# A change to a kernel

A Trainium2 kernel in raw Bass. Each change is traced through the code before it is run; then its result is given, and at the end why.

## The inputs

From the reference program:

~~~python
kernel_name = 'mk_adaln_d1_jaxref_r4_1a3681'
~~~

The reference program's inputs, by name, type and shape:

~~~text
L0_attn_x: float32 [1, 4096, 256]
L0_attn_Wq: float32 [16, 16, 16]
L0_attn_Wp: float32 [256, 256]
L0_attn_bp: float32 [256]
L0_ffn_ln_gamma: float32 [256]
L0_ffn_ln_beta: float32 [256]
L0_ffn_fc1_q: int32 [256, 1024]
L0_ffn_fc1_scales: float32 [2, 1024]
L0_ffn_fc1_bias: float32 [1024]
L0_ffn_fc2_q: int32 [1024, 256]
L0_ffn_fc2_scales: float32 [8, 256]
L0_ffn_fc2_bias: float32 [256]
L0_c: float32 [1, 256]
L0_wmod: float32 [256, 1536]
~~~

## The kernel

This version passes the check below. Parts that the changes do not touch are left out, as marked.

~~~python
from contextlib import ExitStack
import concourse.bass as bass
from concourse import mybir
F32, F16, BF16, I32 = mybir.dt.float32, mybir.dt.float16, mybir.dt.bfloat16, mybir.dt.int32
ALU = mybir.AluOpType
ACT = mybir.ActivationFunctionType
AX = mybir.AxisListType
P = 128
BANK = 512
N, D = 4096, 256
H, E = 16, 16
F = 1024
EPS = 1e-5
TILES = N // P
HALF = N // 2
DC = D // P
FT = F // P
GT = BANK // P
G = N // BANK
# ... lines 20 to 22 left out
KAPPA = float(1 << KAPPA_BITS)
REACH = 120.0
Q_HEADS = 4
Q_GROUPS = H // Q_HEADS
# ... lines 27 to 33 stand in the diff
RSQRT_STEPS = 12
ROUNDS = -(-GROUPS * PAIRS // S_RING)
FIRST = [-(-gg * PAIRS // S_RING) for gg in range(GROUPS + 1)]
TURN_ATT, PROJECT, TURN_Z2, UP, DOWN, PIECES = 0, 2, 6, 8, 24, 40
PARTS = [(0, 2), (2, 4)]
def places(gg):
    length = FIRST[gg + 1] - FIRST[gg]
    ahead = S_RING * FIRST[gg] - gg * PAIRS
    rounds = [1] + list(range(4 if ahead == 2 else 3, length, 2))
    return rounds if length == 22 else rounds[:-1]
def units(gg):
    spans, done = [], 0
    for r in range(FIRST[gg + 1] - FIRST[gg]):
# ... lines 47 to 50 left out
def plan():
    pieces, tanhs, hiddens = {}, {}, {}
    for c in range(1, G):
        free = [FIRST[c * Q_GROUPS + g] + r for g in range(Q_GROUPS) for r in places(c * Q_GROUPS + g)]
        normed = FIRST[c * Q_GROUPS] + 20
        free = free[:TURN_Z2] + [at for at in free[TURN_Z2:] if at > normed]
        more, s = PIECES - len(free), 0
        for at in range(FIRST[c * Q_GROUPS], FIRST[(c + 1) * Q_GROUPS]):
            extra = at in tanhs and at not in free and more > 0
            if at in free or extra:
                pieces[at] = (c - 1, s)
                if UP <= s < DOWN and (s - UP) % DC == DC - 1:
                    tanhs[at + 1] = hiddens[at + 2] = (c - 1, (s - UP) // DC)
                s, more = s + 1, more - extra
# ... lines 65 to 70 stand in the diff
class Scope:
    def __init__(self, ctx, nc, stage):
        self.nc, self.stage, self.stack = nc, stage, ctx.enter_context(ExitStack())
    def take(self, name, words):
        return self.stack.enter_context(self.nc.sbuf_tensor(f"{self.stage}_{name}", [P, words], F32))[:, :]
    def banks(self, name, n):
        return self.stack.enter_context(self.nc.psum_tensor(f"{self.stage}_{name}", [P, n, BANK], F32))[:, :, :]
    def close(self):
        self.stack.close()
def wait(eng, semaphore, value):
    if value > 0:
        eng.wait_ge(semaphore, value)
def keep_running(pe, bank, operand, times):
    for _ in range(times):
        pe.matmul(bank, operand, operand, start=True, stop=True)
def rsqrt_guess(dve, y, v, work, step, n):
    shifted, v_eps = work[:, 0, :], work[:, 2, :]
    k = n * RSQRT_STEPS
    dve.tensor_scalar(v_eps, v, EPS, None, ALU.add).then_inc(step, 1)
    dve.wait_ge(step, k + 1)
    dve.tensor_scalar(shifted.bitcast(I32), v_eps.bitcast(I32), 1, None, ALU.logical_shift_right).then_inc(step, 1)
    dve.wait_ge(step, k + 2)
    dve.tensor_scalar(y.bitcast(I32), shifted.bitcast(I32), -1.0, float(0x5F3759DF), ALU.mult, ALU.add).then_inc(step, 1)
def rsqrt_steps(dve, y, work, step, n, steps):
    square, v_eps = work[:, 1, :], work[:, 2, :]
    k = n * RSQRT_STEPS
    for i in steps:
# ... lines 98 to 102 left out
        dve.scalar_tensor_tensor(out=y, in0=square, scalar=1.5, in1=y, op0=ALU.add, op1=ALU.mult).then_inc(step, 1)
# ... lines 104 to 107 left out
def adaln_layer(nc, x, wq_t, wp_t, bp, gamma, beta, fc1_q, fc1_s, fc1_b, fc2_q, fc2_s, fc2_b,
                c_in, wmod, eye, out):
    ctx = ExitStack()
    def sb(name, shape, dt=F32):
        return ctx.enter_context(nc.sbuf_tensor(name, shape, dt))
    def sem(name):
        return ctx.enter_context(nc.semaphore(name))
    with ctx:
        parts_dram = nc.dram_tensor("parts_dram", [2, D, N], F16, kind="Internal").ap()
        shift_dram = nc.dram_tensor("shift_dram", [2, H, N], F16, kind="Internal").ap()
        ident = sb("ident", [P, P])
        values = sb("values", [P, TILES, H, E1])
        keys = sb("keys", [P, K_RING, Q_HEADS, K_STEPS * P], F16)
        asks = sb("asks", [P, H, BANK], F16)
        w1 = sb("w1", [P, DC, F])
        w2 = sb("w2", [P, FT, D])
        wp = sb("wp", [P, DC, D])
        mod = sb("mod", [P, 4, D])
        mod_col = sb("mod_col", [P, 4])
        bp_ga = sb("bp_ga", [P, D])
        b2_gb = sb("b2_gb", [P, D])
        gamma_col = sb("gamma_col", [P, DC])
        beta_col = sb("beta_col", [P, DC])
# ... lines 131 to 143 stand in the diff
        wmod_sb = a.take("wmod_sb", DC * 6 * D).rearrange("p (k m) -> p k m", k=DC)
        x_flat = a.take("x_in", TILES * D)
        x_in = x_flat.rearrange("p (t d) -> p t d", d=D)
        z_tok = a.take("z_tok", 2 * GT * D).rearrange("p (r t d) -> p r t d", r=2, t=GT)
        h_feat = a.take("h_feat", 2 * DC * BANK).rearrange("p (r k n) -> p r k n", r=2, k=DC)
        q_parts = a.take("q_parts", 2 * DC * BANK).bitcast(F16).rearrange("p (r s n) -> p r s n", r=2, s=2)
        squares = a.take("squares", DC * BANK // 2).bitcast(BF16).rearrange("p (k n) -> p k n", k=DC)
        by_head = a.take("by_head", DC * 32 // 2).bitcast(BF16).rearrange("p (k h) -> p k h", k=DC)
        head_of = a.take("head_of", DC * 32).rearrange("p (k h) -> p k h", k=DC)
        kappa = a.take("kappa", Q_HEADS * K_STEPS * P // 2).bitcast(F16)
# ... lines 154 to 167 left out
        gain_bits = a.take("gain_bits", 3).bitcast(I32)
        root = a.take("root", 2 * BANK).rearrange("p (b n) -> p b n", b=2)
        shift = a.take("shift", 2 * BANK).rearrange("p (b n) -> p b n", b=2)
# ... lines 171 to 182 left out
        const_in, wq_in, head_ready, diag_ready = sem("const_in"), sem("wq_in"), sem("head_ready"), sem("diag_ready")
        c_loaded, mod_in, weights_in = sem("c_loaded"), [sem("mod_in0"), sem("mod_in1")], sem("weights_in")
        x_loaded = [sem(f"x_loaded{g}") for g in range(G)]
        kappa_set, kappa_in, ones_set, head_step = sem("kappa_set"), sem("kappa_in"), sem("ones_set"), sem("head_step")
        c_exp, c_step, wide_ready, mod_mm, mod_copied = sem("c_exp"), sem("c_step"), sem("wide_ready"), sem("mod_mm"), sem("mod_copied")
        col_mm, col_ready, mod_step, w_step = sem("col_mm"), sem("col_ready"), sem("mod_step"), sem("w_step")
        bound_step, bound_mm, gain_step, gains_ready = sem("bound_step"), sem("bound_mm"), sem("gain_step"), sem("gains_ready")
        stats_done, moments_done, rstd_done, z_ready = sem("stats_done"), sem("moments_done"), sem("rstd_done"), sem("z_ready")
        z_turned, h_ready, q_feat_mm, q_tok_mm = sem("z_turned"), sem("h_ready"), sem("q_feat_mm"), sem("q_tok_mm")
        part_hi, part_lo = sem("part_hi"), sem("part_lo")
        parts_stored = [sem("parts_stored0"), sem("parts_stored1")]
        v_copied, sq_ready, norm_mm = sem("v_copied"), sem("sq_ready"), sem("norm_mm")
        top_step, top_turned, top_bc, fits_ready, scale_ready, root_done = (sem(n) for n in (
            "top_step", "top_turned", "top_bc", "fits_ready", "scale_ready", "root_done"))
        shift_ready, hi_ready, shift_split, shift_stored, shift0_in = (sem(n) for n in (
            "shift_ready", "hi_ready", "shift_split", "shift_stored", "shift0_in"))
        k_in, q_in = [sem(f"k_in{r}") for r in range(K_RING)], [sem(f"q_in{g}") for g in range(Q_GROUPS)]
        max_stacks, row_scores, head_max, max_turned = sem("max_stacks"), sem("row_scores"), sem("head_max"), sem("max_turned")
        half_free = [sem("half_free0"), sem("half_free1")]
# ... lines 202 to 206 left out
        def load_keys(eng, part, half):
            group, quarter = divmod(part, 4)
            head, slot = (group % Q_GROUPS) * Q_HEADS, part % K_RING
            first = half * HALF + quarter * K_STEPS * P
# ... lines 211 to 220 left out
        def load_asks(eng, c, group):
            heads = slice(group * Q_HEADS, (group + 1) * Q_HEADS)
            of_head = parts_dram[:, heads.start * E:heads.stop * E, c * BANK:(c + 1) * BANK].rearrange("s (h e) n -> s e h n", e=E)
            for b in range(2):
                rows = asks[64 * b:64 * b + 64, heads, :]
                eng.dma_start(rows[0:E], of_head[0]).then_inc(q_in[group], 16)
                eng.dma_start(rows[E:2 * E], of_head[1]).then_inc(q_in[group], 16)
                eng.dma_start(rows[2 * E:3 * E], of_head[0]).then_inc(q_in[group], 16)
                eng.dma_start(rows[3 * E:3 * E + KEEP], of_head[1, 0:KEEP]).then_inc(q_in[group], 16)
        def load_shifts(eng, c, group):
            heads = slice(group * Q_HEADS, (group + 1) * Q_HEADS)
            for b in range(2):
                eng.dma_start(asks[64 * b + 62:64 * b + 64, heads, :],
                              shift_dram[:, heads, c * BANK:(c + 1) * BANK]).then_inc(q_in[group], 16)
# ... lines 235 to 248 left out
        with nc.Block() as block:
            @block.sync
            def _(sp):
                sp.dma_start(silu_c[:, 0, :], c_in).then_inc(c_loaded, 16)
                for g in range(2):
                    sp.dma_start(x_in[:, GT * g:GT * g + GT, :], x_v[:, GT * g:GT * g + GT, :]).then_inc(x_loaded[g], 16)
                sp.dma_start(wq_rows, wq_t.rearrange("(k r) d e -> (r d) k e", k=DC)).then_inc(wq_in, 16)
                for g in range(2, G):
                    sp.dma_start(x_in[:, GT * g:GT * g + GT, :], x_v[:, GT * g:GT * g + GT, :]).then_inc(x_loaded[g], 16)
                sp.wait_ge(kappa_set, 1)
                for b in range(2):
                    for slot in range(K_RING):
                        sp.dma_start(keys[64 * b + 62:64 * b + 64, slot, :, :],
                                     kappa[0:2, :].rearrange("p (h n) -> p h n", h=Q_HEADS)).then_inc(kappa_in, 16)
                def stored(g):
                    sp.wait_ge(parts_stored[g % 2], (g // 2 + 1) * 16 * DC)
                for g in range(G):
                    sp.wait_ge(part_lo, g + 1)
                    for k in range(DC):
                        sp.dma_start(parts_dram[:, k * P:(k + 1) * P, g * BANK:(g + 1) * BANK].rearrange("s p n -> p s n"),
                                     q_parts[:, g % 2, :, k * BANK:(k + 1) * BANK]).then_inc(parts_stored[g % 2], 16)
                    if g == 1:
                        stored(0)
                        load_asks(sp, 0, 0)
                    if g >= 2:
                        stored(g - 1)
                        if g <= 4:
                            load_keys(sp, g - 2, 0)
                        else:
                            load_keys(sp, g - 5, 1)
                load_keys(sp, 3, 0)
                sp.wait_ge(fits_ready, 1)
                with sp.If(sp.value_load(fits[0:1, 0:1], min_val=0, max_val=1) == 0):
                    stored(G - 2)
                    stored(G - 1)
                    load_fall(sp, 0, 0)
                    sp.wait_ge(max_stacks, FILL_MAX)
                    load_fall(sp, 1, 1)
                    with sp.Fori(2, H) as h:
                        sp.wait_ge(row_scores, (h - 1) * (2 * TILES) + 1)
                        load_fall(sp, h, h % 2)
                    sp.wait_ge(max_stacks, FILL_MAX * H)
                sp.wait_ge(shift_split, 1)
                first_shifts(sp, 0)
                stored(G - 1)
                load_keys(sp, 3, 1)
                stored(G - 2)
            @block.gpsimd
            def _(pool):
                pool.memset(ones, 1.0).then_inc(c_step, 1)
                pool.memset(values[:, :, :, E:E1], 1.0).then_inc(ones_set, 1)
                pool.wait_ge(ones_set, 1)
            @block.scalar
            def _(act):
                wmod_v = wmod.rearrange("(k p) m -> p k m", p=P)
                act.dma_start(ident[:, :], eye).then_inc(const_in, 16)
                act.dma_start(wmod_sb[:, :, 0:2 * D], wmod_v[:, :, 0:2 * D]).then_inc(mod_in[0], 16)
                act.wait_ge(c_loaded, 16)
                act.activation(silu_c[:, 1, :], silu_c[:, 0, :], ACT.Exp, scale=-1.0).then_inc(c_exp, 1)
                def to_features(g):
                    act.wait_ge(z_turned, g + 1)
                    wait(act, q_tok_mm, g - 1)
                    for k in range(DC):
                        last = act.activation(h_feat[:, g % 2, k, :], ps_turn[:, k, :], ACT.Identity,
                                              bias=mod_col[:, k:k + 1], scale=mod_col[:, 2 + k:3 + k])
                    last.then_inc(h_ready, 1)
                act.dma_start(wmod_sb[:, :, 2 * D:], wmod_v[:, :, 2 * D:]).then_inc(mod_in[1], 16)
                act.wait_ge(col_ready, 2)
                to_features(0)
                act.wait_ge(gains_ready, 1)
                for g in range(G):
                    act.wait_ge(q_feat_mm, g + 1)
                    wait(act, parts_stored[g % 2], (g // 2) * (16 * DC))
                    act.activation(q_parts[:, g % 2, 0, :], ps_qf.rearrange("p k n -> p (k n)"), ACT.Copy, scale=double_gain)\
                       .then_inc(part_hi, 1)
                    if g + 1 < G:
                        to_features(g + 1)
                    act.wait_ge(part_hi, g + 1)
                    wait(act, norm_mm, g)
                    act.activation(squares.rearrange("p k n -> p (k n)"), q_parts[:, g % 2, 0, :], ACT.Square).then_inc(sq_ready, 1)
                    act.wait_ge(q_tok_mm, g + 1)
                    act.activation(values[:, g * GT:(g + 1) * GT, :, 0:E],
                                   ps_qt.rearrange("p b (t h e) -> p (b t) h e", h=H, e=E), ACT.Copy).then_inc(v_copied, 1)
                act.wait_ge(scale_ready, 1)
                for b in range(2):
                    act.activation(root[:, b, :], ps_norm[:, b, :], ACT.Sqrt, scale=top_scale).then_inc(root_done, 1)
                for i in range(2):
                    act.wait_ge(mod_mm, i + 1)
                    act.activation(mod[:, 2 * i:2 * i + 2, :], ps_qf[:, i, :].rearrange("p (s d) -> p s d", s=2), ACT.Copy).then_inc(mod_copied, 1)
                act.wait_ge(shift_split, 1)
                first_shifts(act, 1)
                act.activation(silu_c[:, 2, :], silu_c[:, 0, :], ACT.Exp)
            @block.tensor
            def _(pe):
# ... lines 343 to 350 left out
                def turn(g):
                    pe.wait_ge(z_ready, g + 1)
                    wait(pe, h_ready, g)
# ... lines 354 to 371 left out
                for g in range(G):
                    pe.wait_ge(h_ready, g + 1)
                    wait(pe, part_lo, g)
# ... lines 375 to 383 left out
                    pe.wait_ge(gains_ready, 1) if g == 0 else pe.wait_ge(v_copied, g)
# ... lines 385 to 428 left out
            def _(dve):
# ... lines 430 to 442 left out
                def normalise(g):
                    wait(dve, z_turned, g - 1)
# ... lines 445 to 449 left out
                def split(g):
                    dve.wait_ge(part_hi, g + 1)
                    dve.scalar_tensor_tensor(out=q_parts[:, g % 2, 1, :], in0=ps_qf.rearrange("p k n -> p (k n)"), scalar=double_gain,
                                             in1=q_parts[:, g % 2, 0, :], op0=ALU.mult, op1=ALU.subtract).then_inc(part_lo, 1)
# ... lines 454 to 459 left out
                dve.tensor_scalar(silu_c[:, 2, :], silu_c[:, 1, :], 1.0, None, ALU.add).then_inc(c_step, 1)
# ... lines 461 to 466 left out
                dve.tensor_reduce(in_head, ident[:, :].rearrange("p (h e) -> p h e", e=E), AX.X, ALU.add).then_inc(head_ready, 1)
# ... lines 468 to 473 left out
                dve.tensor_scalar(mod_col[:, 2:4], ps_col[:, 2:4], 1.0, None, ALU.add).then_inc(col_ready, 1)
# ... lines 475 to 486 left out
                dve.scalar_tensor_tensor(out=bound[:, 1, :], in0=bound[:, 0, :], scalar=16.0, in1=bound[:, 1, :],
                                         op0=ALU.mult, op1=ALU.add).then_inc(bound_step, 1)
# ... lines 489 to 504 left out
                dve.tensor_scalar(gain_bits[:, 2:3], most.bitcast(I32), 23, None, ALU.logical_shift_right).then_inc(gain_step, 1)
                dve.wait_ge(gain_step, 3)
                dve.tensor_scalar(gain_bits[:, 0:1], gain_bits[:, 2:3], -1.0, 265.0, ALU.mult, ALU.add)
                dve.tensor_scalar(gain_bits[:, 1:2], gain_bits[:, 2:3], 2.0, -147.0, ALU.mult, ALU.add).then_inc(gain_step, 1)
# ... lines 509 to 514 stand in the diff
                later = {0: (4,), 1: (5, 6, 7)}
                for g in range(G):
                    if g > 0 and g + 1 < G:
                        normalise(g + 1)
# ... lines 519 to 539 left out
                dve.tensor_scalar(fits[0:1, :], peak[0:1, :], exp_scale[0:1, :], 4.0 * REACH, ALU.mult, ALU.is_le).then_inc(fits_ready, 1)
# ... lines 541 to 560 left out
                for b in range(2):
                    dve.wait_ge(root_done, b + 1)
                    dve.scalar_tensor_tensor(out=shift[:, b, :], in0=ps_norm[:, b, :], scalar=0.5 / KAPPA, in1=root[:, b, :],
                                             op0=ALU.mult, op1=ALU.add).then_inc(shift_ready, 1)
# ... lines 565 to 567 left out
                    dve.tensor_tensor(shift_parts[:, 1, b, :], shift[:, b, :], shift_parts[:, 0, b, :], ALU.subtract).then_inc(shift_split, 1)
        a.close()
        a = Scope(ctx, nc, "attend")
        probs = a.take("probs", P_RING * 2 * BANK).rearrange("p (s n) -> p s n", n=BANK)
        def tok(name):
# ... lines 573 to 579 stand in the diff
        inverse = a.take("inverse", GT * Q_HEADS).rearrange("p (t h) -> p t h", t=GT)
        st2 = a.take("st2", GT * 6).rearrange("p (t s) -> p t s", t=GT)
        mo2 = a.take("mo2", 2 * GT * 2).rearrange("p (r t s) -> p r t s", r=2, t=GT)
# ... lines 583 to 591 stand in the diff
             "xn_in", "xb_ready", "att_turned", "af_ready", "proj_mm", "x1_ready", "n_stats", "n_mom", "n_rstd", "z1_ready",
             "scaled", "hid_ready", "base_step", "z2_ready", "z2_turned", "fi_ready", "up_mm", "half_ready", "tanh_done",
             "hidden_ready", "down_mm", "y_ready", "y_stored", "tail_turned", "tail_in", "tail_up", "tail_hidden", "tail_down", "tail_base"))
        z2 = z1
        ps_scores = a.banks("scores", 2 * S_RING)
        ps_sums, ps_out = a.banks("sums", 1)[:, 0, :], a.banks("out", 1)[:, 0, :]
        projected = [ps_scores[:, 0, 0:D], ps_scores[:, 3, 0:D], ps_out[:, 0:D], ps_out[:, D:2 * D]]
        summed = [ps_scores[:, 5, :]] + [ps_scores[:, 3, :]] * (len(PARTS) - 2) + [ps_out]
        def wide(v):
            return v.unsqueeze(1).broadcast_to([P, GT, D])
# ... lines 602 to 607 stand in the diff
        def load_x(eng, o):
            eng.dma_start(x_now, x_v[:, o * GT:(o + 1) * GT, :]).then_inc(xn_in, 16)
        def store_y(eng, o, lo, hi):
            eng.dma_start(out_v[:, o * GT + lo:o * GT + hi, :], base[:, lo:hi, :]).then_inc(y_stored, 16)
        with nc.Block() as block:
            @block.sync
            def _(sp):
                for part in range(2):
                    for q in range(4):
                        sp.dma_start(shift_dram[part].rearrange("h (b q n) -> q h b n", b=2, q=4)[q],
                                     shift_parts[32 * q:32 * q + H, part, :, :]).then_inc(shift_stored, 16)
                for group in range(1, Q_GROUPS):
                    load_asks(sp, 0, group)
                sp.dma_start(w1_int, fc1_q.rearrange("(k p) f -> p k f", p=P)).then_inc(weights_in, 16)
                sp.dma_start(w2_int, fc2_q.rearrange("(k p) f -> p k f", p=P)).then_inc(weights_in, 16)
                sp.dma_start(wp[:, :, :], wp_t.rearrange("(k p) f -> p k f", p=P)).then_inc(weights_in, 16)
                sp.dma_start(w1_scale, fc1_s.partition_broadcast(P)).then_inc(weights_in, 16)
                sp.dma_start(w2_scale, fc2_s.partition_broadcast(P)).then_inc(weights_in, 16)
                sp.dma_start(bp_ga[:, :], bp.partition_broadcast(P)).then_inc(weights_in, 16)
                sp.dma_start(b2_gb[:, :], fc2_b.partition_broadcast(P)).then_inc(weights_in, 16)
                sp.dma_start(gamma_col[:, :], gamma).then_inc(weights_in, 16)
                sp.dma_start(beta_col[:, :], beta).then_inc(weights_in, 16)
                sp.dma_start(b1_col[:, :], fc1_b).then_inc(weights_in, 16)
                load_x(sp, 0)
                sp.wait_ge(shift_stored, 16 * 8)
                for part in range(4 * GROUPS):
                    sp.wait_ge(scores_ready, K_PAIRS * (part + 1))
                    if part + K_RING < 4 * GROUPS:
                        load_keys(sp, part + K_RING, 0)
                        load_keys(sp, part + K_RING, 1)
                    c, within = divmod(part, 4 * Q_GROUPS)
                    if within % 4 == 3 and c + 1 < G:
                        load_asks(sp, c + 1, within // 4)
                        load_shifts(sp, c + 1, within // 4)
                    if within == 0 and c > 1:
                        sp.wait_ge(y_ready, 2 * (c - 2) + 2)
                        store_y(sp, c - 2, 2, GT)
                    if within == 8 and c > 0:
                        sp.wait_ge(x1_ready, 2 * c)
                        load_x(sp, c)
                    if within == 14 and c > 0:
                        sp.wait_ge(y_ready, 2 * (c - 1) + 1)
                        store_y(sp, c - 1, 0, 2)
                sp.wait_ge(y_ready, 2 * (G - 2) + 2)
                store_y(sp, G - 2, 2, GT)
                for part, (lo, hi) in enumerate(PARTS):
# ... lines 654 to 659 stand in the diff
                act.reg_load(scale, exp_scale[0:1, 0:1].bitcast(I32))
                def tanh(o, f):
                    act.wait_ge(half_ready, FT * o + f + 1)
                    wait(act, hidden_ready, FT * o + f - 1)
                    act.activation(half_tanh[:, f % 2, :], half_in[:, f % 2, :], ACT.Tanh).then_inc(tanh_done, 1)
                for at in range(ROUNDS):
                    n = S_RING * at
# ... lines 667 to 677 stand in the diff
                    for k in range(DC):
                        act.activation(ffn_in[:, k, cols], ps_scores[:, 4, k * width:(k + 1) * width], ACT.Identity,
                                       bias=beta_col[:, k:k + 1], scale=gamma_col[:, k:k + 1]).then_inc(tail_in, 1)
                    for f in range(FT):
                        act.wait_ge(tail_up, FT * part + f + 1)
                        act.activation(hidden[:, f, cols], ps_scores[:, f % 3, 0:width], ACT.Silu, bias=b1_col[:, f:f + 1]).then_inc(tail_hidden, 1)
            @block.tensor
            def _(pe):
                pe.wait_ge(kappa_in, 16 * 8)
                pe.wait_ge(shift0_in, 16 * 4)
                def scores(n):
                    gg, p = divmod(n, PAIRS)
                    i = n % S_RING
                    c, group = divmod(gg, Q_GROUPS)
                    j, hq = divmod(p, Q_HEADS)
                    part = n // K_PAIRS
                    if n % K_PAIRS == 0:
                        pe.wait_ge(k_in[part % K_RING], FILL_K * (part // K_RING + 1))
                    if p == 0:
                        pe.wait_ge(q_in[group], FILL_Q + (FILL_Q + FILL_SHIFT) * c)
                    if n >= S_RING:
                        pe.wait_ge(copied, n // S_RING) if i == 2 else pe.wait_ge(exps_done, exps_with(n - S_RING))
                    for b in range(2):
                        rows, col = slice(64 * b, 64 * b + 64), (j % K_STEPS) * P
                        last = pe.matmul(ps_scores[:, 2 * i + b, :], keys[rows, part % K_RING, hq, col:col + P],
                                         asks[rows, group * Q_HEADS + hq, :], start=True, stop=True)
                    last.then_inc(scores_ready, 1)
                def weigh(gg, unit):
                    j, b = divmod(unit, 2)
# ... lines 707 to 713 stand in the diff
                    if b == 1:
                        last.then_inc(steps_done, 1)
                def by_columns(to, held, moved, start, stop):
# ... lines 717 to 719 left out
                def turn(bank, source):
                    for t in range(GT):
                        for q in range(4):
                            last = pe.matmul(bank[32 * q:32 * q + 32, t * P:(t + 1) * P],
# ... lines 724 to 728 left out
                def turn_att(o, k, bank):
                    turn(bank, lambda t: att[:, t, k * P:(k + 1) * P]).then_inc(att_turned, 1)
                def project(t, to, ks=range(DC)):
                    for k in ks:
                        last = by_columns(to, att_feat[:, k, t * P:(t + 1) * P], wp[:, k, :], k == 0, k == DC - 1)
                    if DC - 1 in ks:
                        last.then_inc(proj_mm, 1)
                def turn_z2(k, bank):
                    turn(bank, lambda t: z2[:, t, k * P:(k + 1) * P]).then_inc(z2_turned, 1)
                def up(f, k, bank):
                    last = by_columns(bank, w1[:, k, f * P:(f + 1) * P], ffn_in[:, k, :], k == 0, k == DC - 1)
# ... lines 740 to 745 left out
                def out_piece(o, s):
                    if TURN_ATT <= s < TURN_ATT + DC:
                        k = s - TURN_ATT
                        if k == 0:
                            wait(pe, y_ready, 2 * o)
                            pe.wait_ge(group_done, Q_GROUPS * o + 2)
                        else:
                            pe.wait_ge(af_ready, 2 * o + 1)
                            pe.wait_ge(group_done, Q_GROUPS * o + 4)
# ... lines 755 to 767 left out
                    elif UP <= s < UP + DC * FT:
                        f, k = divmod(s - UP, DC)
# ... lines 770 to 775 left out
                    elif DOWN <= s < DOWN + GT * FT // 2:
                        t, pair = divmod(s - DOWN, FT // 2)
                        if s == DOWN:
                            pe.wait_ge(half_ready, FT * o + FT)
                        if t == 0:
                            pe.wait_ge(hidden_ready, FT * o + 2 * pair + 2)
                        elif t == 2 and pair == 0:
# ... lines 783 to 793 stand in the diff
                        if r == 1 and gg > 0:
                            turn_sums(gg - 1)
                        for unit in range(begin, end):
                            weigh(gg, unit)
                        if at in PIECE_IN:
                            out_piece(*PIECE_IN[at])
                o = G - 1
                pe.wait_ge(copied, ROUNDS - 1)
                pe.wait_ge(group_done, Q_GROUPS * o + 2)
                turn_att(o, 0, ps_scores[:, 4, :])
                for unit in range(units(GROUPS - 1)[-1][1], 2 * STEPS):
                    weigh(GROUPS - 1, unit)
# ... lines 806 to 809 left out
                turn_sums(GROUPS - 1)
                pe.wait_ge(group_done, GROUPS)
                turn_att(o, 1, ps_scores[:, 5, :])
# ... lines 813 to 816 left out
                keep_running(pe, ps_scores[:, 1, 0:P], ident[:, :], 40)
                for part, (lo, hi) in enumerate(PARTS):
                    cols, width = slice(lo * P, hi * P), (hi - lo) * P
                    pe.wait_ge(z2_ready, o + part + 1)
                    wait(pe, tail_in, DC * part)
                    for k in range(DC):
                        for t in range(lo, hi):
# ... lines 824 to 827 left out
                    for f in range(FT):
                        wait(pe, tail_hidden, FT * part + f - 2)
# ... lines 830 to 833 left out
                    for t in range(lo, hi):
                        for f in range(FT):
                            if t == lo:
                                pe.wait_ge(tail_hidden, FT * part + f + 1)
                            last = by_columns(summed[part][:, (t - lo) * D:(t - lo + 1) * D],
                                              hidden[:, f, t * P:(t + 1) * P], w2[:, f, :], f == 0, f == FT - 1)
                    last.then_inc(tail_down, 1)
            @block.vector
            def _(dve):
# ... lines 843 to 845 left out
                def divide(gg):
                    c, group = divmod(gg, Q_GROUPS)
                    turned = ps_sums.rearrange("p (t h e) -> p t h e", t=GT, h=Q_HEADS)
                    dve.wait_ge(sums_turned, gg + 1)
                    dve.reciprocal(inverse, turned[:, :, :, E]).then_inc(inverse_ready, 1)
                    dve.wait_ge(inverse_ready, gg + 1)
                    if c > 0 and group == 0:
                        dve.wait_ge(att_turned, 2 * c)
                    cols = slice(group * Q_HEADS * E, (group + 1) * Q_HEADS * E)
                    dve.tensor_tensor(att[:, :, cols].rearrange("p t (h e) -> p t h e", h=Q_HEADS), turned[:, :, :, 0:E],
                                      inverse.unsqueeze(3).broadcast_to([P, GT, Q_HEADS, E]), ALU.mult).then_inc(group_done, 1)
                def take_att(o, k, bank):
                    dve.wait_ge(att_turned, 2 * o + k + 1)
                    dve.tensor_copy(att_feat[:, k, :], bank).then_inc(af_ready, 1)
                def residual(o, b, bank):
                    dve.wait_ge(proj_mm, GT * o + 2 * b + 2)
                    if b == 0:
                        dve.wait_ge(xb_ready, o + 1)
# ... lines 864 to 873 stand in the diff
                def base_of(o, i):
                    if i == 0:
                        wait(dve, y_stored, 32 * o)
                        if o == 0:
                            dve.wait_ge(shift_stored, 16 * 8)
                        dve.tensor_tensor(base, hid, wide(mod[:, 3, :]), ALU.mult).then_inc(base_step, 1)
                    else:
                        dve.wait_ge(base_step, 3 * o + i)
                        dve.tensor_tensor(base, base, [wide(b2_gb[:, :]), x1][i - 1], ALU.add).then_inc(base_step, 1)
# ... lines 883 to 897 left out
                def modulate(o, half):
                    tiles = range(2 * half, 2 * half + 2)
                    dve.wait_ge(n_rstd, (2 * o + 1) * RSQRT_STEPS)
                    wait(dve, base_step, 3 * o)
# ... lines 902 to 910 left out
                def second_norm(o):
                    dve.wait_ge(n_rstd, (2 * o + 2) * RSQRT_STEPS)
                    wait(dve, z2_turned, 2 * o)
# ... lines 914 to 916 left out
                def norms(o, r):
                    if r == 8:
                        dve.wait_ge(x1_ready, 2 * o + 1)
                        wait(dve, n_mom, 2 * o)
# ... lines 921 to 940 left out
                def take_z2(o, k, bank):
                    dve.wait_ge(z2_turned, 2 * o + k + 1)
                    dve.tensor_scalar(ffn_in[:, k, :], bank, gamma_col[:, k:k + 1], beta_col[:, k:k + 1],
                                      ALU.mult, ALU.add).then_inc(fi_ready, 1)
                def take_up(o, f):
                    dve.wait_ge(up_mm, FT * o + f + 1)
                    dve.tensor_scalar(half_in[:, f % 2, :], ps_out, b1_col[:, f:f + 1], 0.5, ALU.add, ALU.mult).then_inc(half_ready, 1)
                def finish_hidden(o, f):
                    dve.wait_ge(tanh_done, FT * o + f + 1)
                    dve.scalar_tensor_tensor(out=hidden[:, f, :], in0=half_tanh[:, f % 2, :], scalar=1.0, in1=half_in[:, f % 2, :],
                                             op0=ALU.add, op1=ALU.mult).then_inc(hidden_ready, 1)
                def finish_y(o, b, bank):
                    dve.wait_ge(down_mm, GT * o + 2 * b + 2)
                    dve.wait_ge(base_step, 3 * o + 3)
                    dve.tensor_tensor(base[:, 2 * b:2 * b + 2, :], bank.rearrange("p (t d) -> p t d", d=D),
                                      base[:, 2 * b:2 * b + 2, :], ALU.add).then_inc(y_ready, 1)
# ... lines 957 to 970 left out
                def modulation(part):
# ... lines 972 to 975 left out
                    elif part == 1:
                        dve.wait_ge(mod_step, 2)
                        dve.tensor_scalar(sign, sign, -1.0, None, ALU.add).then_inc(mod_step, 1)
                        dve.tensor_tensor(negated, negated, gates, ALU.max).then_inc(mod_step, 1)
                    elif part == 2:
                        dve.wait_ge(mod_step, 4)
                        dve.scalar_tensor_tensor(out=gates, in0=negated, scalar=0.25, in1=sign, op0=ALU.max, op1=ALU.mult).then_inc(mod_step, 1)
                        dve.tensor_scalar(mod[:, 2, :], mod[:, 2, :], 1.0, None, ALU.add).then_inc(mod_step, 1)
# ... lines 984 to 987 left out
                def weights(part):
# ... lines 989 to 995 left out
                    elif part in (2, 3):
                        k = part - 2
                        dve.scalar_tensor_tensor(out=w1[:, k, :], in0=w1_int[:, k, :], scalar=-128.0, in1=w1_scale[:, k, :],
                                                 op0=ALU.add, op1=ALU.mult).then_inc(w_step, 1)
                    elif part in (4, 5):
                        rows = slice((part - 4) * FT // 2, (part - 3) * FT // 2)
                        dve.scalar_tensor_tensor(out=w2[:, rows, :], in0=w2_int[:, rows, :], scalar=-128.0, in1=w2_scale[:, rows, :],
                                                 op0=ALU.add, op1=ALU.mult).then_inc(w_step, 1)
                    else:
# ... lines 1005 to 1016 stand in the diff
                            divide(gg - 1)
                        if at in HIDDEN_IN:
                            finish_hidden(*HIDDEN_IN[at])
                        if at in PIECE_IN:
                            after_piece(*PIECE_IN[at])
                        if c > 0 and group == 0:
                            norms(c - 1, r)
                        if c > 0 and group == 2 and r in (14, 16, 18):
# ... lines 1025 to 1029 left out
                        if (group, r) == (3, 12):
                            add_bias(c)
                o = G - 1
                take_att(o, 0, ps_scores[:, 4, :])
                copy_sums(GROUPS - 1)
                divide(GROUPS - 1)
                take_att(o, 1, ps_scores[:, 5, :])
                def wide_part(v, part):
                    lo, hi = PARTS[part]
                    return v.unsqueeze(1).broadcast_to([P, hi - lo, D])
                def stats_of_part(src, part, r):
                    n = 2 * o + 2 * part + r
                    lo, hi = PARTS[part]
                    for t in range(lo, hi):
# ... lines 1044 to 1058 left out
                for part, (lo, hi) in enumerate(PARTS):
                    tiles = slice(lo, hi)
                    dve.wait_ge(proj_mm, GT * o + hi)
# ... lines 1062 to 1070 left out
                    dve.tensor_tensor(hid[:, tiles, :], hid[:, tiles, :], wide_part(mod[:, 1, :], part), ALU.add).then_inc(hid_ready, 1)
# ... lines 1072 to 1075 left out
                for part, (lo, hi) in enumerate(PARTS):
# ... lines 1077 to 1079 left out
                    dve.tensor_tensor(base[:, tiles, :], base[:, tiles, :], wide_part(b2_gb[:, :], part), ALU.add).then_inc(tail_base, 1)
                    dve.wait_ge(tail_base, 3 * part + 2)
                    dve.tensor_tensor(base[:, tiles, :], base[:, tiles, :], x1[:, tiles, :], ALU.add).then_inc(tail_base, 1)
                    dve.wait_ge(tail_base, 3 * part + 3)
                    dve.wait_ge(tail_down, part + 1)
                    dve.tensor_tensor(base[:, tiles, :], summed[part][:, 0:(hi - lo) * D].rearrange("p (t d) -> p t d", d=D),
                                      base[:, tiles, :], ALU.add).then_inc(y_ready, 1)
# ... lines 1087 to 1104 left out
~~~

## The check

Each version is built for the chip and then run in the instruction-level simulator with its race detector on. The run must end, and the outputs must be finite and agree with the reference within bounds. A version can fail by a data race, a semaphore race, a deadlock, NaN or inf, wrong values, a read of memory that it has not written, or a refusal by the build. The simulator fills memory that was never written with NaN and refuses most reads of bytes that still belong to an earlier tile.

## Change 1, to the kernel above

~~~diff
--- before.py
+++ after.py
@@ -27,7 +27,8 @@
 GROUPS = G * Q_GROUPS
 STEPS = TILES // 2
 PAIRS = STEPS * Q_HEADS
-S_RING, P_RING, K_RING = 3, 12, 4
+S_RING, P_RING, K_RING = 3, 15, 4
+BEHIND = 1
 K_STEPS = STEPS // 4
 K_PAIRS = K_STEPS * Q_HEADS
 FILL_K, FILL_Q, FILL_SHIFT = 16 * 8, 16 * 8, 16 * 2
@@ -65,6 +66,21 @@
         assert s == PIECES
     return pieces, tanhs, hiddens
 PIECE_IN, TANH_IN, HIDDEN_IN = plan()
+SPARE = 160
+DIRECT = 2 * BANK - SPARE
+LOG2E = 1.4426950408889634
+LOWEST = -118.0
+ROUNDER = 1.5 * 2.0 ** 23
+CURVE = ((0.7988556027412415, 13.09467887878418), (5.044106960296631, 7.979714870452881))
+LEAD_BITS = float((127 - 7) * 2 ** 23 + 1887232)
+def has_spare(at):
+    gg = max(g for g in range(GROUPS) if FIRST[g] <= max(at - BEHIND, 0))
+    c, group = divmod(gg, Q_GROUPS)
+    r = at - BEHIND - FIRST[gg]
+    return at % 2 == 0 and at + 1 < ROUNDS and not (c > 0 and group == 0 and 7 <= r <= 20)
+SPARE_ROUNDS = [at for at in range(ROUNDS) if has_spare(at)]
+def spares_to(n):
+    return sum(S_RING * at + 2 <= n for at in SPARE_ROUNDS)
 def exps_with(n):
     at, i = divmod(n, S_RING)
     return 2 * at + 1 + i // 2
@@ -131,13 +147,13 @@
         b1_col = sb("b1_col", [P, FT])
         hidden = sb("hidden", [P, FT, BANK])
         z1 = sb("z1", [P, GT, D])
-        gains = sb("gains", [P, 2])
+        gains = sb("gains", [P, 3])
         hidden_flat = hidden[:, :, :].rearrange("p f n -> p (f n)")
         w1_scale = hidden_flat[:, 0:DC * F].rearrange("p (k f) -> p k f", k=DC)
         w2_scale = hidden_flat[:, DC * F:DC * F + FT * D].rearrange("p (k f) -> p k f", k=FT)
         sign, negated = z1[:, 0:2, :], z1[:, 2:4, :]
         w1_int, w2_int = w1[:, :, :].bitcast(I32), w2[:, :, :].bitcast(I32)
-        double_gain, exp_scale = gains[:, 0:1], gains[:, 1:2]
+        double_gain, exp_scale, exp2_scale = gains[:, 0:1], gains[:, 1:2], gains[:, 2:3]
         base = sb("base", [P, GT, D])[:, :, :]
         shift_parts = base.rearrange("p t d -> p (t d)").bitcast(F16).rearrange("p (s b n) -> p s b n", s=2, b=2)
         a = Scope(ctx, nc, "start")
@@ -509,6 +525,7 @@
                 dve.wait_ge(gain_step, 4)
                 dve.tensor_scalar(gains[:, 0:2].bitcast(I32), gain_bits[:, 0:2], 23, None, ALU.logical_shift_left).then_inc(gains_ready, 1)
                 dve.wait_ge(gains_ready, 1)
+                dve.tensor_scalar(exp2_scale, exp_scale, LOG2E, None, ALU.mult).then_inc(gains_ready, 1)
                 stats_of(2)
                 stats_of(3)
                 rstd_of(2, 4, 1)
@@ -573,7 +590,8 @@
             return a.take(name, GT * D).rearrange("p (t d) -> p t d", t=GT)
         att, x_now, x1, hid = tok("att"), tok("x_now"), tok("x1"), tok("hid")
         att_feat = a.take("att_feat", DC * BANK).rearrange("p (k n) -> p k n", k=DC)
-        ffn_in = a.take("ffn_in", DC * BANK).rearrange("p (k n) -> p k n", k=DC)
+        ffn_in = att_feat
+        spare = a.take("spare", 3 * SPARE).rearrange("p (s n) -> p s n", s=3)
         half_in = a.take("half_in", 2 * BANK).rearrange("p (r n) -> p r n", r=2)
         half_tanh = a.take("half_tanh", 2 * BANK).rearrange("p (r n) -> p r n", r=2)
         sums_sb = a.take("sums_sb", BANK)
@@ -583,9 +601,9 @@
         rs2 = a.take("rs2", 2 * GT).rearrange("p (r t) -> p r t", r=2)
         rsqrt_work2 = a.take("rsqrt_work2", 3 * GT).rearrange("p (s t) -> p s t", s=3)
         (sums_cleared, scores_ready, copied, exps_done, steps_done, sums_copied, sums_turned, inverse_ready,
-         group_done) = (sem(n) for n in (
+         group_done, spare_in, spare_done) = (sem(n) for n in (
              "sums_cleared", "scores_ready", "copied", "exps_done", "steps_done", "sums_copied", "sums_turned",
-             "inverse_ready", "group_done"))
+             "inverse_ready", "group_done", "spare_in", "spare_done"))
         (xn_in, xb_ready, att_turned, af_ready, proj_mm, x1_ready, n_stats, n_mom, n_rstd, z1_ready, scaled, hid_ready,
          base_step, z2_ready, z2_turned, fi_ready, up_mm, half_ready, tanh_done, hidden_ready, down_mm, y_ready, y_stored,
          tail_turned, tail_in, tail_up, tail_hidden, tail_down, tail_base) = (sem(n) for n in (
@@ -602,6 +620,9 @@
         def place(n, pairs=1):
             first = 2 * (n % P_RING)
             return probs[:, first:first + 2 * pairs, :]
+        def flat(n, lo, hi):
+            first = 2 * (n % P_RING)
+            return probs[:, first:first + 2, :].rearrange("p s n -> p (s n)")[:, lo:hi]
         def place_free(eng, n):
             if n >= P_RING:
                 eng.wait_ge(steps_done, (n - P_RING) // Q_HEADS + 1)
@@ -654,6 +675,23 @@
                     sp.wait_ge(y_ready, 2 * (G - 1) + part + 1)
                     store_y(sp, G - 1, lo, hi)
                 sp.wait_ge(y_stored, 16 * (2 * (G - 1) + len(PARTS)))
+            @block.gpsimd
+            def _(pool):
+                whole, first, second = (spare[:, i, :] for i in range(3))
+                for k, at in enumerate(SPARE_ROUNDS):
+                    cols = flat(S_RING * at + 2, DIRECT, 2 * BANK)
+                    pool.wait_ge(spare_in, k + 1)
+                    pool.tensor_scalar(whole, cols, 1.0, ROUNDER, ALU.mult, ALU.add)
+                    pool.tensor_scalar(whole, whole, -ROUNDER, 1.0, ALU.add, ALU.mult)
+                    pool.tensor_tensor(second, cols, whole, ALU.subtract)
+                    pool.tensor_scalar(whole.bitcast(I32), whole, 2.0 ** 23, LEAD_BITS, ALU.mult, ALU.add)
+                    pool.tensor_tensor(cols, second, second, ALU.mult)
+                    pool.tensor_scalar(first, second, CURVE[0][0], CURVE[0][1], ALU.mult, ALU.add)
+                    pool.tensor_scalar(second, second, CURVE[1][0], CURVE[1][1], ALU.mult, ALU.add)
+                    pool.tensor_tensor(first, first, cols, ALU.add)
+                    pool.tensor_tensor(second, second, cols, ALU.add)
+                    pool.tensor_tensor(first, first, second, ALU.mult)
+                    pool.tensor_tensor(cols, first, whole, ALU.mult).then_inc(spare_done, 1)
             @block.scalar
             def _(act):
                 scale = ctx.enter_context(act.register("exp_scale"))
@@ -667,11 +705,12 @@
                     act.wait_ge(scores_ready, n + 2)
                     place_free(act, n + 1)
                     act.activation(place(n, 2), ps_scores[:, 0:4, :], ACT.Exp, scale=scale).then_inc(exps_done, 1)
-                    if at in TANH_IN:
-                        tanh(*TANH_IN[at])
+                    if at - BEHIND in TANH_IN:
+                        tanh(*TANH_IN[at - BEHIND])
                     if at + 1 < ROUNDS:
                         act.wait_ge(copied, at + 1)
-                        act.activation(place(n + 2), place(n + 2), ACT.Exp, scale=scale).then_inc(exps_done, 1)
+                        cols = flat(n + 2, 0, DIRECT if at in SPARE_ROUNDS else 2 * BANK)
+                        act.activation(cols, cols, ACT.Exp, scale=scale).then_inc(exps_done, 1)
                 for part, (lo, hi) in enumerate(PARTS):
                     cols, width = slice(lo * P, hi * P), (hi - lo) * P
                     act.wait_ge(tail_turned, part + 1)
@@ -707,7 +746,10 @@
                     if unit == 0:
                         pe.wait_ge(sums_cleared, 1) if gg == 0 else pe.wait_ge(group_done, gg)
                     if b == 0:
-                        pe.wait_ge(exps_done, exps_with(gg * PAIRS + Q_HEADS * j + Q_HEADS - 1))
+                        last_pair = gg * PAIRS + Q_HEADS * j + Q_HEADS - 1
+                        pe.wait_ge(exps_done, exps_with(last_pair))
+                        if spares_to(last_pair) > spares_to(last_pair - Q_HEADS):
+                            pe.wait_ge(spare_done, spares_to(last_pair))
                     for hq in range(Q_HEADS):
                         last = pe.matmul(ps_sums[32 * hq:32 * hq + E1, :], values[:, j + STEPS * b, (gg % Q_GROUPS) * Q_HEADS + hq, :],
                                          place(gg * PAIRS + Q_HEADS * j + hq)[:, b, :], start=(unit == 0), stop=(unit == 2 * STEPS - 1))
@@ -783,11 +825,15 @@
                             pe.wait_ge(y_ready, 2 * o + 1)
                         for f in (2 * pair, 2 * pair + 1):
                             down(t, f, ps_out[:, (t % 2) * D:(t % 2 + 1) * D])
+                def scores_of(at):
+                    for n in range(S_RING * at, min(S_RING * at + S_RING, GROUPS * PAIRS)):
+                        scores(n)
+                for at in range(BEHIND):
+                    scores_of(at)
                 for gg in range(GROUPS):
                     for r, (begin, end) in enumerate(units(gg)):
                         at = FIRST[gg] + r
-                        for n in range(S_RING * at, min(S_RING * at + S_RING, GROUPS * PAIRS)):
-                            scores(n)
+                        scores_of(at + BEHIND)
                         if r == 0 and gg > 0:
                             for unit in range(units(gg - 1)[-1][1], 2 * STEPS):
                                 weigh(gg - 1, unit)
@@ -864,10 +910,19 @@
                         wait(dve, base_step, 3 * o)
                     dve.tensor_tensor(x1[:, 2 * b:2 * b + 2, :], bank.rearrange("p (t d) -> p t d", d=D),
                                       x_now[:, 2 * b:2 * b + 2, :], ALU.add).then_inc(x1_ready, 1)
-                def copy_scores(n):
+                def copy_scores(at):
+                    if at + 1 >= ROUNDS:
+                        return
+                    n = S_RING * at + 2
+                    bank = ps_scores[:, 4:6, :].rearrange("p s n -> p (s n)")
                     dve.wait_ge(scores_ready, n + 1)
                     place_free(dve, n)
-                    dve.tensor_copy(place(n), ps_scores[:, 4:6, :]).then_inc(copied, 1)
+                    if at in SPARE_ROUNDS:
+                        dve.tensor_scalar(flat(n, DIRECT, 2 * BANK), bank[:, DIRECT:2 * BANK], exp2_scale, LOWEST,
+                                          ALU.mult, ALU.max).then_inc(spare_in, 1)
+                        dve.tensor_copy(flat(n, 0, DIRECT), bank[:, 0:DIRECT]).then_inc(copied, 1)
+                    else:
+                        dve.tensor_copy(flat(n, 0, 2 * BANK), bank).then_inc(copied, 1)
                 def add_bias(o):
                     dve.wait_ge(xn_in, 16 * (o + 1))
                     dve.tensor_tensor(x_now, x_now, wide(bp_ga[:, :]), ALU.add).then_inc(xb_ready, 1)
@@ -1005,12 +1060,13 @@
                         dve.wait_ge(w_step, [8, 12][part - 6])
                         for k in range((part - 6) * FT // 2, (part - 5) * FT // 2):
                             dve.tensor_tensor(w2[:, k, :], w2[:, k, :], sign[:, 0, :], ALU.mult).then_inc(w_step, 1)
+                for at in range(BEHIND):
+                    copy_scores(at)
                 for gg in range(GROUPS):
                     c, group = divmod(gg, Q_GROUPS)
                     for r in range(FIRST[gg + 1] - FIRST[gg]):
                         at = FIRST[gg] + r
-                        if at + 1 < ROUNDS:
-                            copy_scores(S_RING * at + 2)
+                        copy_scores(at + BEHIND)
                         if r == 0 and gg > 0:
                             copy_sums(gg - 1)
                         if r == 1 and gg > 0:
~~~

### Trace

1. The hunks in order.
 - Constants: P_RING 12 to 15, BEHIND = 1.
 - New SPARE = 160, DIRECT = 864, curve constants, `has_spare`, `SPARE_ROUNDS`, `spares_to`.
 - `gains` grows to [P, 3]; new `exp2_scale` view.
 - One DVE op writes `exp2_scale` and adds a second increment to `gains_ready`.
 - `ffn_in = att_feat` becomes an alias; new `spare` tile of 480 words.
 - New semaphores `spare_in`, `spare_done`; new helper `flat`.
 - New Pool block, eleven ops per spare round on `spare` and the last 160 columns of a probs slot.
 - ScalarE: `tanh` moved a round later; the second Exp covers only 864 columns in spare rounds.
 - PE: `weigh` waits on `spare_done`; scores run one round ahead.
 - DVE: `copy_scores` takes a round, splits the copy, and runs one round ahead.

2. Space. Probs grows by 3*2*512*4 = 12288 bytes per partition. `ffn_in` gives back 2*512*4 = 4096, `spare` takes 1920, `gains` 4. The net is +10116 bytes. The total cannot be formed in full, since E1 and several start tiles are unseen, and the attend scope competes with the start scope. Known pieces: STEPS = 16, K_STEPS = 4, values 32*16*17*4 = 34816, keys 4*4*512*2 = 16384, asks 16384, w1 8192, w2 8192, wp 2048, mod 4096, hidden 16384, z1 4096, base 4096, bp_ga and b2_gb 2048, ident 512: about 117 KB. Attend: probs 15*4096 = 61440, four toks 16384, att_feat 4096, spare 1920, half_in and half_tanh 8192, sums_sb 2048: about 94 KB. The sum is 211.3 KB decimal against about 208 KiB, about 212,800 bytes.

3. That is close, so it is added in bytes. Persistent: 512+34816+16384+16384+8192+8192+2048+4096+16+1024+1024+8+8+32+16384+4096+12+4096 = 117324. Attend: 61440+16384+4096+1920+4096+4096+2048 = 94080, plus inverse 64, st2 96, mo2 64, rs2 32, work2 48 = 94384. Total 211708, leaving about 1,100 bytes under about 212,800. Hidden start-scope lines take small items (`ones`, `fits`), but that scope is closed before the attend tiles are taken. The chosen SPARE, with `ffn_in` folded into `att_feat`, fits this margin; nothing printed exceeds it.

4. Does `gains_ready` now reach 2 break a wait? ScalarE and PE wait for 1, DVE for 1; the first increment alone meets each. `exp2_scale` is written by DVE in the start block and read by DVE in the next block; the intervening block end and many waits separate them. The op reads `exp_scale` after `dve.wait_ge(gains_ready, 1)`. This closes.

5. Rings. PAIRS = 64, GROUPS = 32, 2048 pairs, ROUNDS = 683. Last round 682 holds 2046 and 2047, i.e. two pairs, so `at + 1 < ROUNDS` excludes its third pair. `place(n, 2)` needs n % 15 never 14: n = 3*at gives 0, 3, 6, 9, 12; slot pairs (12,13) are contiguous. This closes.

6. Can the one-round lead deadlock? At PE round `at`, `scores_of(at+1)` needs `exps_with(3*(at+1)+i-3)`, the Exps of round at, and for i = 2 `copied >= at+1`. Exp of round at for pairs 3at, 3at+1 needs `steps_done >= (3at+1-15)//4+1`. PE has issued weigh for units through round at-1 by then. `units` is partly unseen; take at = 5: pair 16 needs steps_done 1, i.e. pairs 0 to 3 weighed. Those need Exp of round 1, ready long before; rounds 0 to 4 reach it if unit spans follow the old lead. Formerly with ring 12 the scores of round at were followed by weigh in round at, and Exp of at needed (3at+1-12)//4+1 with weigh through at before scores(at+1). Now the threshold is three pairs later, and PE is one round less advanced relative to Exp: exactly one round of three pairs is compensated. For DVE, copy of at+1 needs pair 3at+5-15 = 3at-10; the old copy of at needed 3at+2-12 = 3at-10. Equal.

7. Other waits inside a DVE round: DVE in round at first does `copy_scores(at+1)`, which needs `scores_ready >= 3at+6`, issued by PE at the start of its round at, before that round's weighs and piece. PE's scores(3at+5) needs `copied >= at+1`, given in DVE round at-1. PE's scores of pair 3at+3 need Exp of round at, and ScalarE reaches it after tanh of `at-1-BEHIND`, whose `half_ready` comes from DVE's `after_piece` in an earlier round. TANH_IN[at] = piece round + 1; with ScalarE now at round at'+1, the tanh for piece round p runs in ScalarE round p+2. `half_ready` for p is made in DVE round p. ScalarE round p+2 Exp follows scores issued in PE round p+1. `finish_hidden` runs in DVE round p+2, after `copy_scores(p+3)`, which needs scores of round p+3 issued in PE round p+2; these need the first Exp of p+2, issued before the tanh in program order. No cycle.

8. Does weighing now want `spare_done` too early? The Pool chain for round at starts from the DVE copy in DVE round at-1; PE waits only for pairs ending at or before `last_pair`. Per group of four, `spares_to(last_pair) > spares_to(last_pair-4)` counts every spare pair n in the group; since SPARE_ROUNDS is even only, the pairs are six apart, and every b = 0 unit with a new one waits. The b = 0 wait covers the b = 1 unit, which holds columns 512 to 1023, where the spare columns 864 to 1023 lie. Pool waits on PE only through the DVE copy, whose own waits are for scores issued a round ahead and for the step of a pair 15 earlier, so no cycle. This closes.

9. Pool's own ordering: eleven ops in order with no semaphore between them. The Trainium skill says a Pool instruction reading partitions a different core wrote needs a wait; each core serves its own 16 partitions, and every operand here is full-partition, elementwise, so each core reads only what it wrote. The earlier original code has `pool.wait_ge(ones_set, 1)` after a memset, though that is for end of block. Does the race detector accept same-engine dependencies? DVE code waits between each dependent pair, as the skill's DRAIN warning demands for VectorE; the printed Pool chain has none. The skill's GpSimd page places the hazard only across cores, so this chain is safe on that ground, while the detector's view is not printed.

10. Pool buffer reuse: `spare` of round k+1 is written by Pool after round k's final op, same engine. The final `spare_done` increment follows all earlier ops in order. The cols slot is rewritten by DVE 15 pairs later, after `steps_done`, which follows PE's `spare_done` wait. Disjoint words separate Pool's 864+ from ScalarE's 0 to 863. This closes. No operand lies in PSUM.

11. DVE writes `spare_in` before `copied`. ScalarE waits only for `copied` and reads 0 to 863, so fits. PE's next scores into banks 4, 5 wait for `copied`; the clamp read of bank 5 is earlier on the DVE in-order queue, and its increment precedes. Is that read ordered for the detector? Completion in FIFO order on VectorE is stated as strict FIFO.

12. Values. 1.0*cols + ROUNDER rounds to an integer w; second = fraction f in [-0.5, 0.5]. At f = 0: 13.0947*7.9797 = 104.49. LEAD_BITS mantissa 1887232/2^23 = 0.22498, so lead is 1.22498*2^-7 = 0.0095701; the product is 1.0000. At f = 0.5: (0.25+0.3994+13.0947)=13.7441; (0.25+2.5221+7.9797)=10.7518; product 147.774*0.0095701 = 1.4142. Correct. LOWEST -118: exponent 120-118 = 2, still normal. w*2^23 + LEAD_BITS in fp32 may round, but mantissa 1887232 = 2^13*230.375 = 2^10*1843; sums below 2^31 need spacing of 128. Exact.

13. Alias `ffn_in = att_feat`. Writers: `take_att(o,k)`, then PE projects, then `take_z2` writes the same words, then `up` reads, all for chunk o; next chunk's `take_att` overwrites. `take_z2` waits `z2_turned`, which PE issues after all project matmuls (PROJECT 2 to 5, z2 at 6). `take_att(o+1, 0)` waits `att_turned`, issued by PE after all `up` of o. In the tail, ScalarE writes ffn_in[:, k, cols] for part 0 after `tail_turned`, issued after all projections in PE order. Part 1's columns are 256 to 511, disjoint. DVE's take_att for the tail precedes. This closes.

14. The tail end: `turn_att(o,0,ps_scores[:,4,:])` waits `copied >= ROUNDS-1`, still made. `has_spare` uses FIRST of earlier rounds only; round 0 is spare, max(-1,0) = 0, fine. Tail tanh: the last TANH_IN+1 must be below ROUNDS; pieces in chunk 7 end before the last rounds as `hiddens[at+2]` must be processed by DVE. ScalarE at+1 with at+2 < 683 is included.

15. out_piece banks: `projected` uses scores banks 0, 3 and 5 only in the tail. Pieces in ps_out are not moved relative to DVE. `turn_sums` and group waits unchanged.

16. Weighed together, no printed line yields a certain fault. The riskiest new access is Pool's unsynchronised chain on `spare` and probs columns, closed by per-core partition ownership and the single trailing `spare_done`; second is the space margin of about 1,100 bytes. The forecast is a pass.

Verdict before the run: it passes the check (chance of passing: 69 in 100).

### Result

The version failed with a data race.

~~~text
RaceCondition: Single-core race (core 0)
READ(attend_spare) without proper synchronization with prior op WRITE(attend_spare) which is Pool instruction #8, but this READ is only synchronized with Pool instructions through #6.
Prior Instruction I-2651 :  PL TensorScalarPtr wait:S[spare_in]>=1 out=[dt.float32@attend_spare_set:[[480, 128], [1, 160]]] in=[dt.float32@attend_probs_set+2912:[[15360, 128], [1, 160]], 1, 12582912] op0=AluOpType.mult reverse0=False op1=AluOpType.add reverse1=False apply_transpose=False is_tensor_scalar_addr=False is_scalar_tensor_tensor=False is_tensor_tensor_scan=False negate_second_output=False 
Current Instruction I-2652 :  PL TensorScalarPtr out=[dt.float32@attend_spare_set:[[480, 128], [1, 160]]] in=[dt.float32@attend_spare_set:[[480, 128], [1, 160]], -12582912, 1] op0=AluOpType.add reverse0=False op1=AluOpType.mult reverse1=False apply_transpose=False is_tensor_scalar_addr=False is_scalar_tensor_tensor=False is_tensor_tensor_scan=False negate_second_output=False 
~~~

## Trying a fix

Step 9 names the chain and leaves the detector open; its per-core safety does not satisfy the check. I-2651, Pool instruction #8, writes `attend_spare`; I-2652 reads it, synchronised only through #6. Every later dependence, and reuse of `whole` next round, needs a completion wait too.

~~~diff
--- before.py
+++ after.py
@@ -593,4 +593,5 @@
         ffn_in = att_feat
         spare = a.take("spare", 3 * SPARE).rearrange("p (s n) -> p s n", s=3)
+        spare_step = sem("spare_step")
         half_in = a.take("half_in", 2 * BANK).rearrange("p (r n) -> p r n", r=2)
         half_tanh = a.take("half_tanh", 2 * BANK).rearrange("p (r n) -> p r n", r=2)
@@ -681,15 +682,23 @@
                 for k, at in enumerate(SPARE_ROUNDS):
                     cols = flat(S_RING * at + 2, DIRECT, 2 * BANK)
+                    wait(pool, spare_done, k)
                     pool.wait_ge(spare_in, k + 1)
-                    pool.tensor_scalar(whole, cols, 1.0, ROUNDER, ALU.mult, ALU.add)
-                    pool.tensor_scalar(whole, whole, -ROUNDER, 1.0, ALU.add, ALU.mult)
-                    pool.tensor_tensor(second, cols, whole, ALU.subtract)
+                    pool.tensor_scalar(whole, cols, 1.0, ROUNDER, ALU.mult, ALU.add).then_inc(spare_step, 1)
+                    pool.wait_ge(spare_step, 7 * k + 1)
+                    pool.tensor_scalar(whole, whole, -ROUNDER, 1.0, ALU.add, ALU.mult).then_inc(spare_step, 1)
+                    pool.wait_ge(spare_step, 7 * k + 2)
+                    pool.tensor_tensor(second, cols, whole, ALU.subtract).then_inc(spare_step, 1)
+                    pool.wait_ge(spare_step, 7 * k + 3)
                     pool.tensor_scalar(whole.bitcast(I32), whole, 2.0 ** 23, LEAD_BITS, ALU.mult, ALU.add)
                     pool.tensor_tensor(cols, second, second, ALU.mult)
-                    pool.tensor_scalar(first, second, CURVE[0][0], CURVE[0][1], ALU.mult, ALU.add)
-                    pool.tensor_scalar(second, second, CURVE[1][0], CURVE[1][1], ALU.mult, ALU.add)
+                    pool.tensor_scalar(first, second, CURVE[0][0], CURVE[0][1], ALU.mult, ALU.add).then_inc(spare_step, 1)
+                    pool.wait_ge(spare_step, 7 * k + 4)
+                    pool.tensor_scalar(second, second, CURVE[1][0], CURVE[1][1], ALU.mult, ALU.add).then_inc(spare_step, 1)
+                    pool.wait_ge(spare_step, 7 * k + 5)
                     pool.tensor_tensor(first, first, cols, ALU.add)
-                    pool.tensor_tensor(second, second, cols, ALU.add)
-                    pool.tensor_tensor(first, first, second, ALU.mult)
+                    pool.tensor_tensor(second, second, cols, ALU.add).then_inc(spare_step, 1)
+                    pool.wait_ge(spare_step, 7 * k + 6)
+                    pool.tensor_tensor(first, first, second, ALU.mult).then_inc(spare_step, 1)
+                    pool.wait_ge(spare_step, 7 * k + 7)
                     pool.tensor_tensor(cols, first, whole, ALU.mult).then_inc(spare_done, 1)
             @block.scalar
~~~

Seven increments a round separate every dependent pair; operations left together touch no result of one another, and the wait on `spare_done` guards reuse of `whole`. The patch adds only waits of Pool on its own earlier work, so no new cycle appears. SBUF use is unchanged and one semaphore is added. The main risks are a second race hidden by this early stop, and a later increment not covering earlier Pool operations. Chance of passing: 80 in 100.

The patched version passed the check.

The run bears out the cause and cures the fault for the check; the patched version was not run on a chip. The seven increments and the wait on `spare_done` passed together, so none is proven alone. That last wait guards reuse of `whole`, since `7 * k + 7` comes before the final operation reads it. Overlap between dependent Pool operations is given up, while the offload itself stays. The printed Pool code shows no other place to mend.

## Why change 1 failed

The deciding rule comes from the detector's message: program order on Pool does not order a read after Pool's own write. Before the change no Pool chain existed: Pool ran only two memsets and a wait, and ScalarE's Exp covered the whole slot.

Whether a chip would be harmed is unclear (not run): all operands span 128 partitions from the same start, so each core rereads only its own partitions, and the Trainium skill's GPSIMD reference documents the stale read across different cores.

The trace in hindsight. Step 9 reached the exact place and closed it with "so this chain is safe on that ground, while the detector's view is not printed". It turned a warning about different cores into a guarantee for the same core. The check includes a race detector, and the printed code showed the practice: `rsqrt_guess` places `dve.wait_ge(step, k + 1)` between dependent operations on one engine, which step 9 itself noted for the DVE code. Step 9 was right that `pool.wait_ge(ones_set, 1)` stands at the end of its block, where no Pool operation follows it, so that line settles nothing either way.

Step 10 also closed reuse of `spare` with "same engine", though round k+1 had no wait on round k; the patched version adds `wait(pool, spare_done, k)`. Step 16 named the right risk as its riskiest access but closed it by the same ground. The 211708 bytes in step 3 recount correctly for the tiles it lists. Step 15 misread one name: `projected` holds scores banks 0 and 3 and the two halves of `ps_out`, while bank 5 belongs to `summed`. That slip has no part in the failure.

To carry over. When a change adds a chain of Pool operations through SBUF, check each write-to-read pair, and each reuse, in the same trip or the next, for a semaphore wait that covers the producer or the last reader, or an explicit drain; shared engine and shared partitions do not satisfy the race detector.
